# A change to a kernel

A Trainium2 kernel in raw Bass. Each change is traced through the code before it is run; then its result is given, and at the end why.

## The kernel

This version passes the check below. Parts that the changes do not touch are left out, as marked.

~~~python
from contextlib import ExitStack
import numpy as np
import concourse.bass as bass
import concourse.mybir as mybir
F32 = mybir.dt.float32
F16 = mybir.dt.float16
BF16 = mybir.dt.bfloat16
I32 = mybir.dt.int32
ACT = mybir.ActivationFunctionType
ALU = mybir.AluOpType
AX = mybir.AxisListType
B, T, D = 16, 128, 128
TOK = B * T
NH, HD = 16, 8
F = 512
FB = F // 128
R = 16
NI = 64
NK = 8
CT = 8
CH = CT * B
NCH = T // CT
TILE = 512
NT = TOK // TILE
HB = B // 2
NEWTON_FIRST = 2
NEWTON_PER_CHUNK = 2
NEWTON_SCALED = 20
NEWTONS = 28
NEWTON_SCALE = 1.9
GROUPS = ((0, 128), (128, 384), (512, 512), (1024, 512), (1536, 512))
GROUP_AT = {0: 2, 3: 3, 6: 4}
RSQRT_MAGIC = float(0x5f3759df)
RSQRT_STEPS = 3
QMAX = 127.0
ROUND = 12582912.0
def bc(ap, axis, n):
    v = ap.unsqueeze(axis)
    return v.to_broadcast(list(v.shape[:axis]) + [n] + list(v.shape[axis + 1:]))
def build(nc, d, out):
    with ExitStack() as ctx:
        def sb(name, shape, dt=F32):
            return ctx.enter_context(nc.sbuf_tensor(name, shape, dt))
        def sem(name):
            return ctx.enter_context(nc.semaphore(name))
        psum = ctx.enter_context(nc.psum_tensor("psum", [128, 8, 512], F32))
        bank = [psum[:, i, :] for i in range(8)]
        v_dram = [nc.dram_tensor("v_dram" + str(i), (128, 128), F32, kind="Internal").ap() for i in range(2)]
# ... lines 49 to 52 left out
        ident = sb("ident", [128, 128])
# ... lines 54 to 58 left out
        w_ff = sb("w_ff", [128, 2, F])
# ... lines 60 to 91 left out
        kv = sb("kv", [128, 2, 2, CH])
        v_c = sb("v_c", [128, 2, CT, 16])
# ... lines 94 to 98 left out
        prec = sb("prec", [128, NH])
        pt_par = sb("pt_par", [128, 2, 2, CH])
        attn = sb("attn", [128, NH, HD])
        attn_t = sb("attn_t", [128, CH])
        xx = sb("xx", [128, 2, 128])
        dd = sb("dd", [128, 128])
        two_i = sb("two_i", [128, 2, 128])
        exp_warm = sb("exp_warm", [128, 1])
        fro = sb("fro", [128, 4])
        wabs = sb("wabs", [128, 2, F])
        wq = sb("wq", [128, 2, F])
        wq2 = sb("wq2", [128, 2, F])
        wmax = sb("wmax", [128, 2])
# ... lines 112 to 119 left out
        u_pr = sb("u_pr", [128, B])
# ... lines 121 to 156 left out
        add = sb("add", [128, B, 2])
# ... lines 158 to 168 left out
        ld_c, ld_w, ld_u, ld_att, ld_ff, ld_v, ld_rec, ld_l1 = (
            sem(n) for n in ("ld_c", "ld_w", "ld_u", "ld_att", "ld_ff", "ld_v", "ld_rec", "ld_l1"))
        ld_x = [sem("ld_x" + str(g)) for g in range(len(GROUPS))]
        zeros_set, q_setup, h0_set, s_div = (sem(n) for n in ("zeros_set", "q_setup", "h0_set", "s_div"))
        (c_prod, c_sum, c_max, c_sub, c_exp, c_tot, c_rec, c_wts) = (
            sem(n) for n in ("c_prod", "c_sum", "c_max", "c_sub", "c_exp", "c_tot", "c_rec", "c_wts"))
        (w_abs, w_max, w_row, w_top, w_diag, w_spread, w_scale, w_quot, w_err, w_lora, w_effs) = (sem(n) for n in (
            "w_abs", "w_max", "w_row", "w_top", "w_diag", "w_spread", "w_scale", "w_quot", "w_err", "w_lora", "w_effs"))
        (u_1, u_g, u_2, u_w, n_sq, n_fro, n_neg, n_sum, n_rec, n_x0) = (sem(n) for n in (
            "u_1", "u_g", "u_2", "u_w", "n_sq", "n_fro", "n_neg", "n_sum", "n_rec", "n_x0"))
        (s_qin, s_qkv, s_kv, s_qpar, s_kbd, s_v, s_vd, s_vc, s_vbd, s_sc, s_pmax, s_psub, s_exp, s_psum, s_prec,
         s_pt, s_ptb, s_pv, s_att, s_attt, s_attc, s_o, s_res) = (sem(n) for n in (
             "s_qin", "s_qkv", "s_kv", "s_qpar", "s_kbd", "s_v", "s_vd", "s_vc", "s_vbd", "s_sc", "s_pmax",
             "s_psub", "s_exp", "s_psum", "s_prec", "s_pt", "s_ptb", "s_pv", "s_att", "s_attt", "s_attc", "s_o",
             "s_res"))
        (n_t, n_d, n_x, n_ev) = (sem(n) for n in ("n_t", "n_d", "n_x", "n_ev"))
        (f_lg, f_lgc, f_fc, f_ge, f_pr, f_x) = (sem(n) for n in ("f_lg", "f_lgc", "f_fc", "f_ge", "f_pr", "f_x"))
        (split_w, split_b, split_c, r_mm, r_h16, r_h, r_low) = (
            sem(n) for n in ("split_w", "split_b", "split_c", "r_mm", "r_h16", "r_h", "r_low"))
# ... lines 188 to 190 left out
             "u_mm", "u_cp", "s_init", "s_m", "s_red", "s_s", "y_mm", "x_cp", "x_1", "v_inv", "v_out"))
        (g_rmm, g_zmm, g_cmm, g_rs, g_zs, g_oz, g_hs, g_rh16, g_rh, g_rlo, g_zhs, g_h16, g_h, g_hlo) = (
            sem(n) for n in ("g_rmm", "g_zmm", "g_cmm", "g_rs", "g_zs", "g_oz", "g_hs", "g_rh16", "g_rh", "g_rlo",
                             "g_zhs", "g_h16", "g_h", "g_hlo"))
        (y_pe, y_cp, i_mm, i_cp, q_re, q_mm, q_x, w2_set, o_mm, g_mm, g_cp, stored) = (sem(n) for n in (
            "y_pe", "y_cp", "i_mm", "i_cp", "q_re", "q_mm", "q_x", "w2_set", "o_mm", "g_mm", "g_cp", "stored"))
        block = ctx.enter_context(nc.Block())
        @block.sync
        def _(sp):
            def load_x(g):
                first, n = GROUPS[g]
                at = slice(first, first + n)
                sp.dma_start(x_all[:, at], d["x"][:, at]).then_inc(ld_x[g], 16)
            load_x(0)
            for dst, src in ((w_qkv[:, :, :], "w_qkv"), (kmask[:, :], "kmask"), (w_o[:, :], "w_o"),
                             (vmask[:, :], "vmask")):
                sp.dma_start(dst, d[src]).then_inc(ld_att, 16)
            load_x(1)
            for dst, src in ((c2_w[:, :, :], "c2_w"), (c2_b[:, :], "c2_b")):
                sp.dma_start(dst, d[src]).then_inc(ld_u, 16)
            load_x(2)
            load_x(3)
            load_x(4)
            sp.dma_start(w_ff[:, :, :], d["w_ff"]).then_inc(ld_w, 16)
            for dst, src in ((a_ff[:, :], "a_ff"), (b_ff[:, :], "b_ff"), (bias_ff[:, :], "bias_ff")):
                sp.dma_start(dst, d[src]).then_inc(ld_ff, 16)
            sp.dma_start(w_rec[:, :, :], d["w_rec"]).then_inc(ld_rec, 16)
            for dst, src in ((w_rnn[:, :], "w_rnn"), (w_ax[:, :, :], "w_ax"),
                             (w_out2[:, :], "w_out2"), (v_ri[:, :, :], "v_ri"), (h0_ri[:, :], "h0_ri"),
                             (w_gx[:, :, :], "w_gx"), (b_gx[:, :, :], "b_gx"), (b_rnn[:, :], "b_rnn"), (w_q[:, :], "w_q"),
                             (b_q[:, :], "b_q"), (w_in[:, :], "w_in"), (b_in[:, :], "b_in"), (w1[:, :], "w1"),
                             (b1[:, :], "b1"), (w2[:, :], "w2"), (b2[:, :], "b2"), (w_y[:, :], "w_y"),
                             (b_y[:, :], "b_y")):
                sp.dma_start(dst, d[src]).then_inc(ld_l1, 16)
            for c in range(NCH):
                par = c % 2
                sp.wait_ge(s_v, c + 1)
                if c >= 2:
                    sp.wait_ge(s_vc, 128 * (c - 1))
                sp.dma_start(v_dram[par], kv[:, par, 1, :]).then_inc(s_vd, 16)
                sp.wait_ge(s_vd, 16 * (c + 1))
                if c >= 2:
                    sp.wait_ge(s_vbd, c - 1)
                for e in range(8):
                    sp.dma_start(v_c[16 * e:16 * e + 16, par, :, :],
                                 v_dram[par][:, 16 * e:16 * e + 16].rearrange("(o k) x -> k o x", o=CT)).then_inc(s_vc, 16)
            with sp.Fori(0, NCH // 2) as p:
                sp.wait_ge(q_x, 2 * p + 2)
                sp.dma_start(out[:, bass.ds(p * 2 * CH, 2 * CH)],
                             x_all[:, bass.ds(p * 2 * CH, 2 * CH)]).then_inc(stored, 16)
            sp.wait_ge(stored, 16 * (NCH // 2))
        W_LOADS, U_LOADS, ATT_LOADS, FF_LOADS, V_LOADS, L1_LOADS = 16 * 1, 16 * 2, 16 * 5, 16 * 3, 16 * 2, 16 * 18
        @block.gpsimd
        def _(pool):
# ... lines 245 to 265 left out
            def split_biases(step):
# ... lines 267 to 269 left out
                elif step == 1:
                    pool.tensor_tensor(b_r1[:, :, :], b_gx[:, :, :], b_s[:, 0, :, :], ALU.subtract).then_inc(split_b, 1)
                elif step == 2:
                    pool.tensor_copy(b_s[:, 1, :, :], b_r1[:, :, :]).then_inc(split_b, 1)
                else:
                    pool.tensor_tensor(b_s[:, 2, :, :], b_r1[:, :, :], b_s[:, 1, :, :], ALU.subtract).then_inc(split_b, 1)
                pool.wait_ge(split_b, step + 2)
            def k_heads(c, par):
                pool.wait_ge(s_kv, c + 1)
                if not (isinstance(c, int) and c < 2):
                    pool.wait_ge(s_sc, c - 1)
                pool.tensor_tensor(kbd[:, par, :, :, :],
                                   bc(kv[:, par, 0, :].rearrange("p (o s) -> p o s", o=CT), 2, 8),
                                   bc(bc(kmask[:, :], 1, CT), 3, 16), ALU.mult).then_inc(s_kbd, 1)
                pool.wait_ge(s_kbd, c + 1)
            def v_heads(c, par):
                pool.wait_ge(s_vc, 128 * (c + 1))
                if c >= 2:
                    pool.wait_ge(s_pv, c - 1)
                pool.tensor_tensor(vbd[:, par, :, :, :], bc(v_c[:, par, :, :].rearrange("p o (h e) -> p (o h) e", h=2), 2, 8),
                                   bc(bc(vmask[:, :], 1, 2 * CT), 3, 8), ALU.mult).then_inc(s_vbd, 1)
                pool.wait_ge(s_vbd, c + 1)
            def attention(c, par, front, back, ahead, ahead2):
                if ahead:
# ... lines 294 to 301 left out
                    split_biases(c - 8)
            pool.wait_ge(ld_att, ATT_LOADS)
            k_heads(0, 0)
            run_attention(pool, attention)
        ZEROS = 8
        def cond_psum(g):
            return bank[5 if g >= 2 else g][:, 0:GROUPS[g][1]]
        def fc_psum(t, k):
            return bank[(1, 0, 2, 3)[k]] if t == 0 else bank[2 + k % 2]
        def proj_psum(t):
            return bank[6] if 0 < t < NT - 1 else bank[7]
        FFN_AT = ({1: (2, 3), 2: (4, 5), 3: (6, 7)}, {5: (0,), 6: (1,)})
        RELU_AT = ({0: (6,), 1: (7,)}, {4: (0,), 5: (1, 2), 6: (3, 4), 7: (5,)})
        def gate(w, par):
            return bank[2 * par + w % 2][:, CH * (w // 2):CH * (w // 2) + CH]
        @block.tensor
        def _(pe):
            pe.wait_ge(zeros_set, 1)
            def cond_sum(g):
                first, n = GROUPS[g]
                pe.wait_ge(c_prod, g + 1)
                pe.matmul(cond_psum(g), ones[:, :], prod[:, first:first + n], start=True, stop=True).then_inc(c_sum, 1)
            def element_logits(step):
                if step == 0:
                    pe.wait_ge(ld_u, U_LOADS)
                    pe.wait_ge(c_sub, 1)
                    pe.matmul(bank[0][:, 0:B], c2_w[:, 0, :], cond[:, :], start=True, stop=True).then_inc(u_1, 1)
                else:
                    pe.wait_ge(u_g, 1)
                    pe.matmul(bank[0][:, B:2 * B], c2_w[:, 1, :], u_c2[:, :], start=True, stop=True).then_inc(u_2, 1)
            def weight_max(step):
                if step == 0:
                    pe.wait_ge(w_max, 1)
                    pe.matmul(bank[0][0:2, 0:128], wmax[:, :], ident[:, :], start=True, stop=True).then_inc(w_row, 1)
                else:
                    pe.wait_ge(w_diag, 1)
                    pe.matmul(bank[0][:, 128:130], ones[0:2, :], wdiag[:, :], start=True, stop=True).then_inc(w_spread, 1)
            pe.wait_ge(ld_c, 16)
            cond_sum(0)
            pe.wait_ge(n_fro, 1)
            pe.matmul(bank[7][:, 0:1], ones[:, :], fro[:, 0:1], start=True, stop=True).then_inc(n_sum, 1)
            def low_rank(part):
                pe.wait_ge(ld_ff, FF_LOADS)
                if part == 0:
                    pe.wait_ge(w_scale, 1)
                    pe.matmul(bank[0][:, :], a_ff[:, 0:128], b_ff[:, 0:F], start=True, stop=True).then_inc(w_lora, 1)
                else:
                    for k in range(FB):
                        mm = pe.matmul(bank[1][:, 128 * k:128 * k + 128], a_ff[:, 128 + 128 * k:256 + 128 * k],
                                       b_ff[:, F:F + 128], start=True, stop=True)
                    mm.then_inc(w_lora, 1)
            def newton_t(n):
                if n >= NEWTONS:
                    return
                if n == 0:
                    pe.wait_ge(n_x0, 1)
                else:
                    pe.wait_ge(n_ev, n)
                pe.matmul(bank[7][:, 0:128], a_t[:, :], xx[:, 0, :], start=True, stop=True).then_inc(n_t, 1)
            def newton_x(n):
                if n >= NEWTONS:
                    return
                pe.wait_ge(n_d, n + 1)
                pe.matmul(bank[7][:, 128:256], xx[:, 1, :], dd[:, :], start=True, stop=True)
                pe.matmul(bank[7][:, 256:384], dd[:, :], xx[:, 1, :], start=True, stop=True).then_inc(n_x, 1)
            def qkv(c, par):
                pe.wait_ge(s_qin, c + 1)
                if not (isinstance(c, int) and c == 0):
                    pe.wait_ge(s_qpar, 2 * c)
                for i in range(2):
                    pe.matmul(bank[4][:, 128 * i:128 * i + 128], w_qkv[:, i, :], qin[:, par, :], start=True, stop=True)
                pe.matmul(bank[4][:, 256:384], qin[:, par, :], w_qkv[:, 2, :], start=True, stop=True).then_inc(s_qkv, 1)
            def ff_logits(t):
                pe.wait_ge(s_res, NCH // NT * (t + 1))
                if t == 0:
                    pe.wait_ge(w_effs, 1)
                else:
                    pe.wait_ge(f_lgc, t)
# ... lines 380 to 382 left out
            def attn_o(b):
                pe.wait_ge(s_attc, b + 1)
                pe.matmul(bank[6][:, 256:384], w_o[:, :], attn_t[:, :], start=True, stop=True).then_inc(s_o, 1)
            def attention(c, par, front, back, ahead, ahead2):
                n, odd, b = NEWTON_FIRST + NEWTON_PER_CHUNK * c, 1 - par, c - 1
                if front:
                    pe.wait_ge(s_kbd, c + 1)
                    pe.wait_ge(s_qpar, 2 * c + 2)
                if back:
                    if c - 1 in GROUP_AT:
                        pe.wait_ge(c_sub, GROUP_AT[c - 1] + 1)
                    pe.wait_ge(s_exp, c)
                    for h in range(2):
                        mm = pe.transpose(bank[5][:, 128 * h:128 * h + 128], probs[:, 8 * h:8 * h + 8, :], ident[:, :])
                    mm.then_inc(s_pt, 1)
                if front:
                    for g in range(4):
                        for h in range(2):
                            for o in range(2):
                                mm = pe.matmul(psum[32 * g:32 * g + 32, 2 + h, 0:128],
                                               q_par[64 * h:64 * h + 64, par, o, 32 * g:32 * g + 32],
                                               kbd[64 * h:64 * h + 64, par, 2 * g + o, :, :],
                                               start=(o == 0), stop=(o == 1))
                    mm.then_inc(s_sc, 1)
                if not (isinstance(c, int) and c < 2):
                    attn_o(c - 2)
                newton_x(n - 1)
                if ahead:
                    qkv(c + 1, odd)
                if c in (6, 7):
                    weight_max(c - 6)
                if c == 0:
                    element_logits(1)
                if c in (NCH - 4, NCH - 3):
                    low_rank(c - NCH + 4)
                if c == NCH - 2:
                    ff_logits(0)
                if c == NCH - 1:
                    ff_fc(0, 0)
                if not front:
# ... lines 423 to 426 left out
                if back:
                    pe.wait_ge(s_ptb, 2 * c)
                    pe.wait_ge(s_vbd, c)
                if c >= 2:
                    pe.wait_ge(s_res, c - 1)
# ... lines 432 to 436 left out
                                               pt_par[:, o, h, 32 * g:32 * g + 32],
                                               vbd[:, odd, 2 * (2 * g + o) + h, :, :],
                                               start=(o == 0), stop=(o == 1))
                    mm.then_inc(s_pv, 1)
                if not front:
                    ff_fc(0, 3)
                if c in GROUP_AT:
                    cond_sum(GROUP_AT[c])
                if front:
                    newton_t(n + 1)
                if c == NCH - 1:
                    ff_fc(0, 1)
                if back:
                    pe.wait_ge(s_att, c)
                    pe.transpose(bank[6][:, 128:256], attn[:, :, :], ident[:, :]).then_inc(s_attt, 1)
                if not front:
                    ff_proj(0, 0)
                    ff_proj(0, 1)
                    attn_o(c - 1)
            def ff_fc(t, k):
                pe.wait_ge(f_lgc, t + 1)
                if t == 0:
                    if k == 0:
                        pe.wait_ge(w_effs, 2)
                    if k == 2:
                        pe.wait_ge(s_psub, NCH)
                else:
                    pe.wait_ge(f_ge, FB * t + k - 1)
                pe.matmul(fc_psum(t, k)[:, :], w_eff[:, 0, 128 * k:128 * k + 128], logits[:, t % 2, :],
                          start=True, stop=True).then_inc(f_fc, 1)
# ... lines 467 to 510 left out
            def bias(ps, w, first):
                for part in range(3):
                    pe.matmul(ps, b_s[:, part, w, :], ones_b[:, :], start=(first and part == 0), stop=False,
                              skip_group_check=True)
            def rnn_in(k, par):
                pe.matmul(bank[5][:, CH * par:CH * par + CH], w_rnn[:, :], x_all[:, bass.ds(k * CH, CH)],
                          start=True, stop=False, skip_group_check=True)
            def gate_x(w, par, c):
                pe.matmul(gate(w, par), w_gx[:, w, :], x_all[:, bass.ds(c * CH, CH)], start=False,
                          stop=False, skip_group_check=True)
# ... lines 521 to 527 left out
            def nothing():
                pass
# ... lines 530 to 536 left out
            def scan_y(parts):
                for w in parts:
                    mm = pe.matmul(bank[6][:, 0:CH], g_out[:, w, :], s_all[:, w, :, :], start=(w == 0), stop=(w == 2))
                if 2 in parts:
                    mm.then_inc(y_mm, 1)
# ... lines 542 to 635 left out
        def _(act):
# ... lines 637 to 642 left out
            def element_gelu():
                act.wait_ge(ld_u, U_LOADS)
                act.wait_ge(u_1, 1)
                act.activation(u_c2[:, :], bank[0][:, 0:B], ACT.Gelu, bias=c2_b[:, 0:1]).then_inc(u_g, 1)
                act.activation(exp_warm[:, :], ones[:, 0:1], ACT.Exp)
            def cond_exp(g):
                first, n = GROUPS[g]
                act.wait_ge(c_sub, g + 1)
                act.activation(wts[:, first:first + n], prod[:, first:first + n], ACT.Exp,
                               scale=float(D) ** -0.5).then_inc(c_exp, 1)
            def newton_ev(n):
                if n >= NEWTONS:
                    return
                act.wait_ge(n_x, n + 1)
                act.activation(xx[:, :, :], bank[7][:, 128:384], ACT.Copy).then_inc(n_ev, 1)
            def q_parts(c, par):
                for o in range(2):
                    src = bank[4][:, 0:CH].rearrange("p (g o s) -> p g o s", g=4, o=2)[:, :, o, :]
                    dst = q_par[:, par, o, :].rearrange("p (g o s) -> p g o s", g=4, o=2)[:, :, o, :]
                    act.activation(dst, src, ACT.Copy).then_inc(s_qpar, 1)
            def kv_parts(c, par):
                if not (isinstance(c, int) and c < 2):
                    act.wait_ge(s_kbd, c - 1)
                    act.wait_ge(s_vd, 16 * (c - 1))
                act.wait_ge(s_qkv, c + 1)
                act.activation(kv[:, par, 0, :], bank[4][:, 128:256], ACT.Copy).then_inc(s_kv, 1)
                act.activation(kv[:, par, 1, :].rearrange("p (n h e) -> p h n e", n=8, h=2),
                               bank[4][:, 256:384].rearrange("p (h n e) -> p h n e", h=2, n=8), ACT.Copy).then_inc(s_v, 1)
            def attention(c, par, front, back, ahead, ahead2):
                n, odd = NEWTON_FIRST + NEWTON_PER_CHUNK * c, 1 - par
# ... lines 673 to 679 left out
                if front:
                    act.wait_ge(s_psub, c + 1)
                    if back:
                        act.wait_ge(s_psum, c)
                    act.activation(probs[:, :, :], pshift[:, :, :], ACT.Exp, scale=HD ** -0.5).then_inc(s_exp, 1)
                if ahead:
                    kv_parts(c + 1, odd)
# ... lines 687 to 691 left out
                    ff_gelu(0, 1)
                if back:
                    act.wait_ge(s_attt, c)
                    act.activation(attn_t[:, :], bank[6][:, 128:256], ACT.Copy).then_inc(s_attc, 1)
                if c in GROUP_AT:
                    cond_exp(GROUP_AT[c])
                if c == 4:
                    act.wait_ge(ld_w, W_LOADS)
                    act.activation(wabs[:, :, :], w_ff[:, :, :], ACT.Abs).then_inc(w_abs, 1)
            cond_exp(0)
            act.wait_ge(zeros_set, ZEROS)
            kv_parts(0, 0)
            q_parts(0, 0)
            newton_ev(0)
            cond_exp(1)
            element_gelu()
            def ff_gelu(t, k):
                act.wait_ge(f_fc, FB * t + k + 1)
                if t == 0 and k == 0:
                    act.wait_ge(ld_ff, FF_LOADS)
                if t >= 2 and k == 0:
                    act.wait_ge(f_pr, t - 1)
                act.activation(g_ff[:, t % 2, k, :], fc_psum(t, k)[:, :], ACT.Gelu,
                               bias=bias_ff[:, k:k + 1]).then_inc(f_ge, 1)
# ... lines 716 to 718 left out
            def ff_step(t, j):
                if 2 <= j < 2 + FB:
                    ff_gelu(t, j - 2)
            act.wait_ge(ld_l1, L1_LOADS)
            act.wait_ge(h0_set, 2)
            def square_step(c1, i):
                act.wait_ge(a_y, (RSQRT_STEPS + 1) * c1 + i + 1)
                act.activation(rsq_t[:, :, :], rsq[:, :, :], ACT.Square).then_inc(a_yy, 1)
# ... lines 727 to 792 left out
                        for kk in RELU_AT[par].get(j, ()):
                            act.activation(relu[:, kk, :], s_ff[:, :], ACT.Relu, bias=b1[:, kk:kk + 1],
                                           scale=w1[:, kk:kk + 1]).then_inc(q_re, 1)
            run_ticks(act, tick)
        @block.vector
        def _(dve):
            def weights_max():
                dve.wait_ge(w_abs, 1)
                dve.wait_ge(ld_w, W_LOADS)
                dve.tensor_reduce(wmax[:, :], wabs[:, :, :], AX.X, ALU.max).then_inc(w_max, 1)
            def weights_top():
                dve.wait_ge(w_row, 1)
                dve.tensor_reduce(wtop[:, :], bank[0][0:2, 0:128], AX.X, ALU.max).then_inc(w_top, 1)
                dve.wait_ge(w_top, 1)
                dve.tensor_scalar(wdiag[:, :], ident[0:2, 0:2], wtop[:, 0:1], None, ALU.mult).then_inc(w_diag, 1)
            def weights_scale():
                dve.wait_ge(w_spread, 1)
                top = bank[0][:, 128:130]
                dve.tensor_scalar(wrem[:, 0, :], top, 1.0 / QMAX, None, ALU.mult).then_inc(s_div, 1)
                dve.wait_ge(s_div, 1)
                dve.scalar_tensor_tensor(wrem[:, 1, :], wrem[:, 0, :], -QMAX - 1, top, ALU.mult, ALU.add).then_inc(s_div, 1)
                dve.wait_ge(s_div, 2)
                dve.tensor_tensor(wrem[:, 2, :], wrem[:, 1, :], wrem[:, 0, :], ALU.add).then_inc(s_div, 1)
                dve.wait_ge(s_div, 3)
                dve.scalar_tensor_tensor(wscale[:, :], wrem[:, 2, :], 1.0 / QMAX, wrem[:, 0, :],
                                         ALU.mult, ALU.add).then_inc(w_scale, 1)
                dve.wait_ge(w_scale, 1)
                dve.reciprocal(winv[:, :], wscale[:, :]).then_inc(s_div, 1)
                dve.wait_ge(s_div, 4)
            def weights_quant(step):
                if step == 0:
                    for k in range(2):
                        dve.tensor_scalar(wq[:, k, :], w_ff[:, k, :], winv[:, k:k + 1], None, ALU.mult).then_inc(w_quot, 1)
                elif step == 1:
                    dve.wait_ge(w_quot, 2)
                    dve.tensor_scalar(wq2[:, :, :], wq[:, :, :], ROUND, ROUND, ALU.add, ALU.subtract).then_inc(q_setup, 1)
                elif step == 2:
                    dve.wait_ge(q_setup, 2)
                    dve.tensor_scalar(wq[:, :, :], wq2[:, :, :], -QMAX - 1, QMAX, ALU.max, ALU.min).then_inc(q_setup, 1)
                elif step == 3:
                    dve.wait_ge(q_setup, 3)
                    for k in range(2):
                        dve.scalar_tensor_tensor(wq2[:, k, :], wq[:, k, :], wscale[:, k:k + 1], w_ff[:, k, :],
                                                 ALU.mult, ALU.subtract).then_inc(w_err, 1)
                else:
                    dve.wait_ge(w_err, 2)
                    dve.tensor_tensor(wq[:, :, :], w_ff[:, :, :], wq2[:, :, :], ALU.add).then_inc(q_setup, 1)
            def weights_eff(k):
                dve.wait_ge(q_setup, 4)
                dve.wait_ge(w_lora, k + 1)
                dve.scalar_tensor_tensor(w_eff[:, k, :], bank[k][:, :], 2.0, wq[:, k, :],
                                         ALU.mult, ALU.add).then_inc(w_effs, 1)
            def newton_norm():
                dve.wait_ge(ld_v, V_LOADS)
                dve.tensor_tensor(dd[:, :], a_n[:, :], a_n[:, :], ALU.mult).then_inc(n_sq, 1)
                dve.wait_ge(n_sq, 1)
                dve.tensor_reduce(fro[:, 0:1], dd[:, :], AX.X, ALU.add).then_inc(n_fro, 1)
                dve.tensor_scalar(a_n[0:64, 64:128], a_n[0:64, 64:128], -1.0, None, ALU.mult).then_inc(n_neg, 1)
                dve.tensor_scalar(a_t[64:128, 0:64], a_t[64:128, 0:64], -1.0, None, ALU.mult).then_inc(n_neg, 1)
            def by_b(ap):
                return ap.rearrange("p (t b) -> p t b", b=B)
            def group(g):
                first, n = GROUPS[g]
                return slice(first, first + n), slice(first // B, (first + n) // B), n // B
            def cond_prod(g):
                at, _, n = group(g)
                dve.wait_ge(ld_x[g], 16)
                dve.tensor_tensor(by_b(prod[:, at]), by_b(x_all[:, at]), bc(cond[:, :], 1, n),
                                  ALU.mult).then_inc(c_prod, 1)
            def cond_shift(g):
                at, times, _ = group(g)
                dve.wait_ge(c_sum, g + 1)
                dve.tensor_reduce(smax[:, times], by_b(cond_psum(g)), AX.X, ALU.max).then_inc(c_max, 1)
                dve.wait_ge(c_max, g + 1)
                dve.tensor_tensor(by_b(prod[:, at]), by_b(cond_psum(g)), bc(smax[:, times], 2, B),
                                  ALU.subtract).then_inc(c_sub, 1)
            def cond_norm(g):
                at, times, _ = group(g)
                dve.wait_ge(c_exp, g + 1)
                wt = by_b(wts[:, at])
                dve.tensor_reduce(ssum[:, times], wt, AX.X, ALU.add).then_inc(c_tot, 1)
                dve.wait_ge(c_tot, g + 1)
                dve.reciprocal(srec[:, times], ssum[:, times]).then_inc(c_rec, 1)
                dve.wait_ge(c_rec, g + 1)
                dve.tensor_tensor(wt, wt, bc(srec[:, times], 2, B), ALU.mult).then_inc(c_wts, 1)
            def newton_d(n):
                if n >= NEWTONS:
                    return
                scaled = n < NEWTON_SCALED
                dve.wait_ge(n_t, n + 1)
                dve.scalar_tensor_tensor(dd[:, :], bank[7][:, 0:128], -NEWTON_SCALE if scaled else -1.0,
                                         two_i[:, 0 if scaled else 1, :], ALU.mult, ALU.add).then_inc(n_d, 1)
            def q_in(c, par):
                if c in (4, 8, 12):
                    dve.wait_ge(c_wts, 2 + c // 4)
                dve.tensor_tensor(qin[:, par, :], x_all[:, bass.ds(c * CH, CH)], wts[:, bass.ds(c * CH, CH)],
                                  ALU.mult).then_inc(s_qin, 1)
            def attn_out(b):
                dve.wait_ge(s_prec, b + 1)
                dve.wait_ge(s_pv, b + 1)
                dve.tensor_tensor(attn[:, :, :], bank[6][:, 0:128].rearrange("p (h e) -> p h e", h=NH),
                                  bc(prec[:, :], 2, HD), ALU.mult).then_inc(s_att, 1)
            def residual(b):
                dve.wait_ge(s_o, b + 1)
                xb = x_all[:, bass.ds(b * CH, CH)]
                dve.tensor_tensor(xb, bank[6][:, 256:384], xb, ALU.add).then_inc(s_res, 1)
            def ff_in(t):
                dve.wait_ge(f_lg, t + 1)
                if t >= 2:
                    dve.wait_ge(f_fc, FB * (t - 1))
                dve.tensor_tensor(by_b(logits[:, t % 2, :]), by_b(bank[0][:, :]), bc(u_pr[:, :], 1, TILE // B),
                                  ALU.add).then_inc(f_lgc, 1)
            def attention(c, par, front, back, ahead, ahead2):
# ... lines 906 to 911 left out
                if front:
                    dve.wait_ge(s_sc, c + 1)
                    sc = psum[:, 2:4, 0:128].rearrange("p k (h t) -> p k h t", h=8)
                    dve.tensor_reduce(pmax[:, :].rearrange("p (k h) -> p k h", k=2), sc, AX.X, ALU.max).then_inc(s_pmax, 1)
                if back:
                    dve.wait_ge(s_psum, c)
                    dve.reciprocal(prec[:, :], psumr[:, :]).then_inc(s_prec, 1)
                if front:
                    dve.wait_ge(s_pmax, c + 1)
                    dve.tensor_tensor(pshift[:, :, :].rearrange("p (k h) t -> p k h t", k=2), sc,
                                      bc(pmax[:, :].rearrange("p (k h) -> p k h", k=2), 3, 16),
                                      ALU.subtract).then_inc(s_psub, 1)
                if not (isinstance(c, int) and c < 2):
                    residual(c - 2)
                if front:
                    newton_d(n)
                if back:
                    attn_out(c - 1)
                if c == NCH - 2:
                    dve.wait_ge(u_w, 1)
                    ff_in(0)
                if not front:
                    residual(c - 1)
                if c in GROUP_AT:
                    cond_shift(GROUP_AT[c])
                if front:
                    newton_d(n + 1)
                if 8 <= c < 13:
                    weights_quant(c - 8)
                if c + 1 in GROUP_AT:
                    cond_prod(GROUP_AT[c + 1])
                if c - 1 in GROUP_AT:
                    cond_norm(GROUP_AT[c - 1])
                if c in (NCH - 4, NCH - 3):
                    weights_eff(c - NCH + 4)
                if c == 0:
                    dve.wait_ge(u_2, 1)
                    dve.tensor_copy(u_pr[:, :], bank[0][:, B:2 * B]).then_inc(u_w, 1)
                if c == 5:
                    weights_max()
                if c == 6:
                    weights_top()
                if c == 7:
                    weights_scale()
                if isinstance(c, int) and c == NCH - 3:
                    dve.tensor_copy(c_hi[:, :], cond[:, :]).then_inc(split_c, 1)
                    dve.wait_ge(split_c, 1)
                    dve.tensor_tensor(c_lo[:, :], cond[:, :], c_hi[:, :], ALU.subtract).then_inc(split_c, 1)
            dve.wait_ge(ld_c, 16)
            cond_prod(0)
# ... lines 962 to 968 left out
            dve.reciprocal(fro[:, 1:2], bank[7][:, 0:1]).then_inc(n_rec, 1)
            dve.wait_ge(n_rec, 1)
            dve.wait_ge(n_neg, 2)
            dve.tensor_scalar(xx[:, 0, :], a_t[:, :], fro[:, 1:2], 2.0, ALU.mult, ALU.mult)
            dve.tensor_scalar(xx[:, 1, :], a_n[:, :], fro[:, 1:2], 2.0, ALU.mult, ALU.mult).then_inc(n_x0, 1)
            dve.wait_ge(ld_att, ATT_LOADS)
            dve.tensor_scalar(two_i[:, 0, :], ident[:, :], 2 * NEWTON_SCALE, None, ALU.mult)
            dve.tensor_scalar(two_i[:, 1, :], ident[:, :], 2.0, None, ALU.mult).then_inc(q_setup, 1)
            dve.wait_ge(q_setup, 1)
            newton_d(0)
            cond_shift(1)
            dve.wait_ge(zeros_set, ZEROS)
            cond_norm(1)
            newton_d(1)
# ... lines 983 to 986 left out
            def ff_out(t):
                dve.wait_ge(f_pr, t + 1)
                xt = x_all[:, TILE * t:TILE * t + TILE]
                dve.scalar_tensor_tensor(xt, proj_psum(t)[:, :], bias_ff[:, FB:FB + 1], xt,
                                         ALU.add, ALU.add).then_inc(f_x, 1)
            dve.wait_ge(ld_l1, L1_LOADS)
            dve.tensor_copy(h0_3[:, 1:3], h0_ri[:, :]).then_inc(h0_set, 1)
            dve.tensor_scalar(h0_3[:, 0:1], h0_ri[:, 1:2], -1.0, None, ALU.mult).then_inc(h0_set, 1)
            ff_out(0)
            def ff_step(t, j):
                if j == 0 and t >= 2:
                    ff_out(t - 1)
                if j == 0:
                    ff_in(t)
# ... lines 1001 to 1014 left out
            def magnitude(c1):
                dve.wait_ge(a_sq, c1 + 1)
                dve.tensor_tensor(mag[:, :, :], ax2[:, :, 0, :], ax2[:, :, 1, :], ALU.add).then_inc(a_mag, 1)
            def rsqrt_guess(c1):
                dve.wait_ge(a_mag, c1 + 1)
                dve.tensor_scalar(rsq[:, :, :].bitcast(I32), mag[:, :, :].bitcast(I32), -0.5, RSQRT_MAGIC,
                                  ALU.mult, ALU.add).then_inc(a_y, 1)
            def rsqrt_u(c1, i):
                dve.wait_ge(a_yy, RSQRT_STEPS * c1 + i + 1)
                dve.scalar_tensor_tensor(rsq_u[:, :, :], rsq_t[:, :, :], -0.5, mag[:, :, :],
                                         ALU.mult, ALU.mult).then_inc(a_myy, 1)
            def rsqrt_y(c1, i):
                dve.wait_ge(a_myy, RSQRT_STEPS * c1 + i + 1)
                dve.scalar_tensor_tensor(rsq[:, :, :], rsq_u[:, :, :], 1.5, rsq[:, :, :],
                                         ALU.add, ALU.mult).then_inc(a_y, 1)
            def scan_root(c1):
                dve.wait_ge(a_y, (RSQRT_STEPS + 1) * (c1 + 1))
                dve.tensor_tensor(root[:, :, :], mag[:, :, :], rsq[:, :, :], ALU.mult).then_inc(a_root, 1)
            def scan_inputs(c1, par):
                dve.wait_ge(a_root, c1 + 1)
                dve.wait_ge(a_cp, c1 + 1)
                dve.tensor_tensor(xc[:, par, 1:3, 1:CT + 1, :].rearrange("p c t b -> p c (t b)"), ax[:, 1, :, :],
                                  bc(root[:, 1, :], 1, 2), ALU.mult).then_inc(a_xc, 1)
            def a_denominator(c1):
                dve.wait_ge(a_mag, c1 + 1)
                dve.tensor_scalar(den_a[:, :], mag[:, 0, :], 1.0, None, ALU.add).then_inc(a_den, 1)
            def a_inverse(c1, half):
                dve.wait_ge(a_den, c1 + 1)
                at = slice(NI // 2 * half, NI // 2 * half + NI // 2)
                dve.reciprocal(inv_a[:, at], den_a[:, at]).then_inc(a_inv, 1)
            def gate_factor(c1):
                dve.wait_ge(a_inv, 2 * c1 + 2)
                dve.tensor_tensor(fac_a[:, :], root[:, 0, :], inv_a[:, :], ALU.mult).then_inc(a_fac, 1)
# ... lines 1048 to 1055 left out
            def scan_start(c2):
                dve.wait_ge(u_cp, c2 + 1)
                dve.tensor_tensor(s_w[:, :, :], s_end[:, :, :], u_first[:, :, :], ALU.add).then_inc(s_init, 1)
                dve.wait_ge(s_init, c2 + 1)
                dve.wait_ge(a_a4, c2 + 1)
# ... lines 1061 to 1073 left out
            def result(pair, half):
                dve.wait_ge(q_mm, pair + 1)
                at = bass.ds(pair * 2 * CH + half * CH, CH)
                dve.scalar_tensor_tensor(x_all[:, at], bank[7][:, 256 + CH * half:256 + CH * half + CH], b_y[:, 0:1],
                                         x_all[:, at], ALU.add, ALU.add).then_inc(q_x, 1)
            def scan_all(c2, h):
                dve.wait_ge(s_m, CT * c2 + CT)
                rows = slice(64 * h, 64 * h + 64)
                m = m3[rows, :, :, :].rearrange("p (t b) c k -> p k c t b", t=CT)
                dve.tensor_tensor(s_all[rows, 0:2, :, HB * h:HB * h + HB], m[:, 0], m[:, 1], ALU.add).then_inc(s_s, 1)
# ... lines 1084 to 1195 left out
def run_attention(eng, attention):
    def one(c):
        attention(c, c % 2, c < NCH, c >= 1, c + 1 < NCH, c + 2 < NCH)
    for c in range(NCH + 1):
        one(c)
def run_ticks(eng, tick):
    def one(k):
        tick(k, k % 2, k < NCH, 1 <= k <= NCH, 2 <= k <= NCH + 1, 3 <= k <= NCH + 2, 4 <= k <= NCH + 3,
             5 <= k <= NCH + 4, (k - 5) // 2)
    for k in range(7):
        one(k)
    with eng.Fori(1, NCH // 2 - 3) as i:
        tick(2 * i + 5, 1, True, True, True, True, True, True, i)
        tick(2 * i + 6, 0, True, True, True, True, True, True, i)
    for k in range(NCH - 1, NCH + 5):
        one(k)
def kernel(**inputs):
# ... lines 1213 to 1262 left out
    d = {k: nc.dram_tensor("in_" + k, v.shape, mybir.dt.from_np(v.dtype), kind="ExternalInput").ap()
         for k, v in arrays.items()}
    out = nc.dram_tensor("out_t", (D, TOK), F32, kind="ExternalOutput").ap()
# ... lines 1266 to 1269 left out
~~~

## The check

Each version is built for the chip and then run in the instruction-level simulator with its race detector on. The run must end, and the outputs must be finite and agree with the reference within bounds. A version can fail by a data race, a semaphore race, a deadlock, NaN or inf, wrong values, a read of memory that it has not written, or a refusal by the build. The simulator fills memory that was never written with NaN and refuses most reads of bytes that still belong to an earlier tile. The race detector takes semaphore waits and drains, with what follows from them, as order. Queue order serves between TensorE's matmuls and transposes, except in the row-tile case below; on another engine it does not order a compute instruction's write after an earlier compute instruction's read, whatever the distance. It also counts as data races, when nothing orders them, two engines on one PSUM bank and 32-partition quadrant, reads included; two matmuls from different row tiles of one tiling mode into one bank and quadrant; and two Pool instructions in which different Q7 cores both read or both write the same 16 partitions, the cores being counted from each operand's start partition. A wait on an engine's compute instruction covers its earlier compute instructions. Most reads of SBUF or PSUM bytes last written under another tensor's name are refused, padding included.

## Change 1, to the kernel above

~~~diff
--- before.py
+++ after.py
@@ -25,9 +25,9 @@
 HB = B // 2
 NEWTON_FIRST = 2
 NEWTON_PER_CHUNK = 2
-NEWTON_SCALED = 20
-NEWTONS = 28
-NEWTON_SCALE = 1.9
+NEWTON_SCALES = (1.9, 1.68, 1.3, 1.0)
+NEWTON_COUNTS = (20, 1, 1, 4)
+NEWTONS = sum(NEWTON_COUNTS)
 GROUPS = ((0, 128), (128, 384), (512, 512), (1024, 512), (1536, 512))
 GROUP_AT = {0: 2, 3: 3, 6: 4}
 RSQRT_MAGIC = float(0x5f3759df)
@@ -102,7 +102,7 @@
         attn_t = sb("attn_t", [128, CH])
         xx = sb("xx", [128, 2, 128])
         dd = sb("dd", [128, 128])
-        two_i = sb("two_i", [128, 2, 128])
+        two_i = sb("two_i", [128, len(NEWTON_SCALES), 128])
         exp_warm = sb("exp_warm", [128, 1])
         fro = sb("fro", [128, 4])
         wabs = sb("wabs", [128, 2, F])
@@ -172,13 +172,13 @@
         zeros_set, q_setup, h0_set, s_div = (sem(n) for n in ("zeros_set", "q_setup", "h0_set", "s_div"))
         (c_prod, c_sum, c_max, c_sub, c_exp, c_tot, c_rec, c_wts) = (
             sem(n) for n in ("c_prod", "c_sum", "c_max", "c_sub", "c_exp", "c_tot", "c_rec", "c_wts"))
-        (w_abs, w_max, w_row, w_top, w_diag, w_spread, w_scale, w_quot, w_err, w_lora, w_effs) = (sem(n) for n in (
-            "w_abs", "w_max", "w_row", "w_top", "w_diag", "w_spread", "w_scale", "w_quot", "w_err", "w_lora", "w_effs"))
+        (w_abs, w_max, w_row, w_top, w_diag, w_spread, w_scale, w_quot, w_round, w_err, w_lora, w_effs) = (sem(n) for n in (
+            "w_abs", "w_max", "w_row", "w_top", "w_diag", "w_spread", "w_scale", "w_quot", "w_round", "w_err", "w_lora", "w_effs"))
         (u_1, u_g, u_2, u_w, n_sq, n_fro, n_neg, n_sum, n_rec, n_x0) = (sem(n) for n in (
             "u_1", "u_g", "u_2", "u_w", "n_sq", "n_fro", "n_neg", "n_sum", "n_rec", "n_x0"))
-        (s_qin, s_qkv, s_kv, s_qpar, s_kbd, s_v, s_vd, s_vc, s_vbd, s_sc, s_pmax, s_psub, s_exp, s_psum, s_prec,
+        (s_qin, s_qkv, s_kv, s_qpar, s_kbd, s_v, s_vd0, s_vc0, s_vd, s_vc, s_vbd, s_sc, s_pmax, s_psub, s_exp, s_psum, s_prec,
          s_pt, s_ptb, s_pv, s_att, s_attt, s_attc, s_o, s_res) = (sem(n) for n in (
-             "s_qin", "s_qkv", "s_kv", "s_qpar", "s_kbd", "s_v", "s_vd", "s_vc", "s_vbd", "s_sc", "s_pmax",
+             "s_qin", "s_qkv", "s_kv", "s_qpar", "s_kbd", "s_v", "s_vd0", "s_vc0", "s_vd", "s_vc", "s_vbd", "s_sc", "s_pmax",
              "s_psub", "s_exp", "s_psum", "s_prec", "s_pt", "s_ptb", "s_pv", "s_att", "s_attt", "s_attc", "s_o",
              "s_res"))
         (n_t, n_d, n_x, n_ev) = (sem(n) for n in ("n_t", "n_d", "n_x", "n_ev"))
@@ -194,6 +194,10 @@
                              "g_zhs", "g_h16", "g_h", "g_hlo"))
         (y_pe, y_cp, i_mm, i_cp, q_re, q_mm, q_x, w2_set, o_mm, g_mm, g_cp, stored) = (sem(n) for n in (
             "y_pe", "y_cp", "i_mm", "i_cp", "q_re", "q_mm", "q_x", "w2_set", "o_mm", "g_mm", "g_cp", "stored"))
+        def v_blocks(queue, par, landed):
+            for e in range(8):
+                queue.dma_start(v_c[16 * e:16 * e + 16, par, :, :],
+                                v_dram[par][:, 16 * e:16 * e + 16].rearrange("(o k) x -> k o x", o=CT)).then_inc(landed, 16)
         block = ctx.enter_context(nc.Block())
         @block.sync
         def _(sp):
@@ -222,18 +226,18 @@
                              (b1[:, :], "b1"), (w2[:, :], "w2"), (b2[:, :], "b2"), (w_y[:, :], "w_y"),
                              (b_y[:, :], "b_y")):
                 sp.dma_start(dst, d[src]).then_inc(ld_l1, 16)
-            for c in range(NCH):
+            for c in range(1, NCH):
                 par = c % 2
                 sp.wait_ge(s_v, c + 1)
-                if c >= 2:
-                    sp.wait_ge(s_vc, 128 * (c - 1))
+                if c == 2:
+                    sp.wait_ge(s_vc0, 128)
+                if c >= 3:
+                    sp.wait_ge(s_vc, 128 * (c - 2))
                 sp.dma_start(v_dram[par], kv[:, par, 1, :]).then_inc(s_vd, 16)
-                sp.wait_ge(s_vd, 16 * (c + 1))
+                sp.wait_ge(s_vd, 16 * c)
                 if c >= 2:
                     sp.wait_ge(s_vbd, c - 1)
-                for e in range(8):
-                    sp.dma_start(v_c[16 * e:16 * e + 16, par, :, :],
-                                 v_dram[par][:, 16 * e:16 * e + 16].rearrange("(o k) x -> k o x", o=CT)).then_inc(s_vc, 16)
+                v_blocks(sp, par, s_vc)
             with sp.Fori(0, NCH // 2) as p:
                 sp.wait_ge(q_x, 2 * p + 2)
                 sp.dma_start(out[:, bass.ds(p * 2 * CH, 2 * CH)],
@@ -283,7 +287,10 @@
                                    bc(bc(kmask[:, :], 1, CT), 3, 16), ALU.mult).then_inc(s_kbd, 1)
                 pool.wait_ge(s_kbd, c + 1)
             def v_heads(c, par):
-                pool.wait_ge(s_vc, 128 * (c + 1))
+                if c == 0:
+                    pool.wait_ge(s_vc0, 128)
+                else:
+                    pool.wait_ge(s_vc, 128 * c)
                 if c >= 2:
                     pool.wait_ge(s_pv, c - 1)
                 pool.tensor_tensor(vbd[:, par, :, :, :], bc(v_c[:, par, :, :].rearrange("p o (h e) -> p (o h) e", h=2), 2, 8),
@@ -305,7 +312,7 @@
             run_attention(pool, attention)
         ZEROS = 8
         def cond_psum(g):
-            return bank[5 if g >= 2 else g][:, 0:GROUPS[g][1]]
+            return bank[min(g, 1)][:, 0:GROUPS[g][1]]
         def fc_psum(t, k):
             return bank[(1, 0, 2, 3)[k]] if t == 0 else bank[2 + k % 2]
         def proj_psum(t):
@@ -320,6 +327,8 @@
             def cond_sum(g):
                 first, n = GROUPS[g]
                 pe.wait_ge(c_prod, g + 1)
+                if g >= 2:
+                    pe.wait_ge(c_sub, g)
                 pe.matmul(cond_psum(g), ones[:, :], prod[:, first:first + n], start=True, stop=True).then_inc(c_sum, 1)
             def element_logits(step):
                 if step == 0:
@@ -331,7 +340,7 @@
                     pe.matmul(bank[0][:, B:2 * B], c2_w[:, 1, :], u_c2[:, :], start=True, stop=True).then_inc(u_2, 1)
             def weight_max(step):
                 if step == 0:
-                    pe.wait_ge(w_max, 1)
+                    pe.wait_ge(w_max, 2)
                     pe.matmul(bank[0][0:2, 0:128], wmax[:, :], ident[:, :], start=True, stop=True).then_inc(w_row, 1)
                 else:
                     pe.wait_ge(w_diag, 1)
@@ -389,8 +398,6 @@
                     pe.wait_ge(s_kbd, c + 1)
                     pe.wait_ge(s_qpar, 2 * c + 2)
                 if back:
-                    if c - 1 in GROUP_AT:
-                        pe.wait_ge(c_sub, GROUP_AT[c - 1] + 1)
                     pe.wait_ge(s_exp, c)
                     for h in range(2):
                         mm = pe.transpose(bank[5][:, 128 * h:128 * h + 128], probs[:, 8 * h:8 * h + 8, :], ident[:, :])
@@ -409,10 +416,12 @@
                 newton_x(n - 1)
                 if ahead:
                     qkv(c + 1, odd)
-                if c in (6, 7):
-                    weight_max(c - 6)
+                if c in (6, 8):
+                    weight_max(c // 8)
                 if c == 0:
                     element_logits(1)
+                if c in GROUP_AT:
+                    cond_sum(GROUP_AT[c])
                 if c in (NCH - 4, NCH - 3):
                     low_rank(c - NCH + 4)
                 if c == NCH - 2:
@@ -440,8 +449,6 @@
                     mm.then_inc(s_pv, 1)
                 if not front:
                     ff_fc(0, 3)
-                if c in GROUP_AT:
-                    cond_sum(GROUP_AT[c])
                 if front:
                     newton_t(n + 1)
                 if c == NCH - 1:
@@ -663,7 +670,10 @@
             def kv_parts(c, par):
                 if not (isinstance(c, int) and c < 2):
                     act.wait_ge(s_kbd, c - 1)
-                    act.wait_ge(s_vd, 16 * (c - 1))
+                    if c == 2:
+                        act.wait_ge(s_vd0, 16)
+                    else:
+                        act.wait_ge(s_vd, 16 * (c - 2))
                 act.wait_ge(s_qkv, c + 1)
                 act.activation(kv[:, par, 0, :], bank[4][:, 128:256], ACT.Copy).then_inc(s_kv, 1)
                 act.activation(kv[:, par, 1, :].rearrange("p (n h e) -> p h n e", n=8, h=2),
@@ -695,16 +705,20 @@
                     act.activation(attn_t[:, :], bank[6][:, 128:256], ACT.Copy).then_inc(s_attc, 1)
                 if c in GROUP_AT:
                     cond_exp(GROUP_AT[c])
-                if c == 4:
+                if c == 1:
                     act.wait_ge(ld_w, W_LOADS)
                     act.activation(wabs[:, :, :], w_ff[:, :, :], ACT.Abs).then_inc(w_abs, 1)
             cond_exp(0)
             act.wait_ge(zeros_set, ZEROS)
             kv_parts(0, 0)
+            act.wait_ge(s_v, 1)
+            act.dma_start(v_dram[0], kv[:, 0, 1, :]).then_inc(s_vd0, 16)
             q_parts(0, 0)
             newton_ev(0)
             cond_exp(1)
             element_gelu()
+            act.wait_ge(s_vd0, 16)
+            v_blocks(act, 0, s_vc0)
             def ff_gelu(t, k):
                 act.wait_ge(f_fc, FB * t + k + 1)
                 if t == 0 and k == 0:
@@ -796,10 +810,10 @@
             run_ticks(act, tick)
         @block.vector
         def _(dve):
-            def weights_max():
+            def weights_max(k):
                 dve.wait_ge(w_abs, 1)
                 dve.wait_ge(ld_w, W_LOADS)
-                dve.tensor_reduce(wmax[:, :], wabs[:, :, :], AX.X, ALU.max).then_inc(w_max, 1)
+                dve.tensor_reduce(wmax[:, k:k + 1], wabs[:, k, :], AX.X, ALU.max).then_inc(w_max, 1)
             def weights_top():
                 dve.wait_ge(w_row, 1)
                 dve.tensor_reduce(wtop[:, :], bank[0][0:2, 0:128], AX.X, ALU.max).then_inc(w_top, 1)
@@ -825,20 +839,20 @@
                         dve.tensor_scalar(wq[:, k, :], w_ff[:, k, :], winv[:, k:k + 1], None, ALU.mult).then_inc(w_quot, 1)
                 elif step == 1:
                     dve.wait_ge(w_quot, 2)
-                    dve.tensor_scalar(wq2[:, :, :], wq[:, :, :], ROUND, ROUND, ALU.add, ALU.subtract).then_inc(q_setup, 1)
+                    dve.tensor_scalar(wq2[:, :, :], wq[:, :, :], ROUND, ROUND, ALU.add, ALU.subtract).then_inc(w_round, 1)
                 elif step == 2:
-                    dve.wait_ge(q_setup, 2)
-                    dve.tensor_scalar(wq[:, :, :], wq2[:, :, :], -QMAX - 1, QMAX, ALU.max, ALU.min).then_inc(q_setup, 1)
+                    dve.wait_ge(w_round, 1)
+                    dve.tensor_scalar(wq[:, :, :], wq2[:, :, :], -QMAX - 1, QMAX, ALU.max, ALU.min).then_inc(w_round, 1)
                 elif step == 3:
-                    dve.wait_ge(q_setup, 3)
+                    dve.wait_ge(w_round, 2)
                     for k in range(2):
                         dve.scalar_tensor_tensor(wq2[:, k, :], wq[:, k, :], wscale[:, k:k + 1], w_ff[:, k, :],
                                                  ALU.mult, ALU.subtract).then_inc(w_err, 1)
                 else:
                     dve.wait_ge(w_err, 2)
-                    dve.tensor_tensor(wq[:, :, :], w_ff[:, :, :], wq2[:, :, :], ALU.add).then_inc(q_setup, 1)
+                    dve.tensor_tensor(wq[:, :, :], w_ff[:, :, :], wq2[:, :, :], ALU.add).then_inc(w_round, 1)
             def weights_eff(k):
-                dve.wait_ge(q_setup, 4)
+                dve.wait_ge(w_round, 3)
                 dve.wait_ge(w_lora, k + 1)
                 dve.scalar_tensor_tensor(w_eff[:, k, :], bank[k][:, :], 2.0, wq[:, k, :],
                                          ALU.mult, ALU.add).then_inc(w_effs, 1)
@@ -878,10 +892,16 @@
             def newton_d(n):
                 if n >= NEWTONS:
                     return
-                scaled = n < NEWTON_SCALED
+                s = sum(n >= sum(NEWTON_COUNTS[:i]) for i in range(1, len(NEWTON_COUNTS)))
                 dve.wait_ge(n_t, n + 1)
-                dve.scalar_tensor_tensor(dd[:, :], bank[7][:, 0:128], -NEWTON_SCALE if scaled else -1.0,
-                                         two_i[:, 0 if scaled else 1, :], ALU.mult, ALU.add).then_inc(n_d, 1)
+                if s:
+                    dve.wait_ge(q_setup, len(NEWTON_SCALES))
+                dve.scalar_tensor_tensor(dd[:, :], bank[7][:, 0:128], -NEWTON_SCALES[s],
+                                         two_i[:, s, :], ALU.mult, ALU.add).then_inc(n_d, 1)
+            def newton_tables(part):
+                for s in range(1, len(NEWTON_SCALES)) if part else (0,):
+                    dve.tensor_scalar(two_i[:, s, :], ident[:, :], 2 * NEWTON_SCALES[s], None,
+                                      ALU.mult).then_inc(q_setup, 1)
             def q_in(c, par):
                 if c in (4, 8, 12):
                     dve.wait_ge(c_wts, 2 + c // 4)
@@ -925,6 +945,27 @@
                     residual(c - 2)
                 if front:
                     newton_d(n)
+                if c in GROUP_AT:
+                    cond_shift(GROUP_AT[c])
+                if c == 0:
+                    dve.wait_ge(u_2, 1)
+                    dve.tensor_copy(u_pr[:, :], bank[0][:, B:2 * B]).then_inc(u_w, 1)
+                if c == 1:
+                    newton_tables(1)
+                if c - 1 in GROUP_AT:
+                    cond_norm(GROUP_AT[c - 1])
+                if c + 1 in GROUP_AT:
+                    cond_prod(GROUP_AT[c + 1])
+                if c in (2, 5):
+                    weights_max(c // 5)
+                if c == 6:
+                    weights_top()
+                if c == 8:
+                    weights_scale()
+                if 8 <= c < 13:
+                    weights_quant(c - 8)
+                if c in (NCH - 3, NCH - 2):
+                    weights_eff(c - NCH + 3)
                 if back:
                     attn_out(c - 1)
                 if c == NCH - 2:
@@ -932,27 +973,8 @@
                     ff_in(0)
                 if not front:
                     residual(c - 1)
-                if c in GROUP_AT:
-                    cond_shift(GROUP_AT[c])
                 if front:
                     newton_d(n + 1)
-                if 8 <= c < 13:
-                    weights_quant(c - 8)
-                if c + 1 in GROUP_AT:
-                    cond_prod(GROUP_AT[c + 1])
-                if c - 1 in GROUP_AT:
-                    cond_norm(GROUP_AT[c - 1])
-                if c in (NCH - 4, NCH - 3):
-                    weights_eff(c - NCH + 4)
-                if c == 0:
-                    dve.wait_ge(u_2, 1)
-                    dve.tensor_copy(u_pr[:, :], bank[0][:, B:2 * B]).then_inc(u_w, 1)
-                if c == 5:
-                    weights_max()
-                if c == 6:
-                    weights_top()
-                if c == 7:
-                    weights_scale()
                 if isinstance(c, int) and c == NCH - 3:
                     dve.tensor_copy(c_hi[:, :], cond[:, :]).then_inc(split_c, 1)
                     dve.wait_ge(split_c, 1)
@@ -972,8 +994,7 @@
             dve.tensor_scalar(xx[:, 0, :], a_t[:, :], fro[:, 1:2], 2.0, ALU.mult, ALU.mult)
             dve.tensor_scalar(xx[:, 1, :], a_n[:, :], fro[:, 1:2], 2.0, ALU.mult, ALU.mult).then_inc(n_x0, 1)
             dve.wait_ge(ld_att, ATT_LOADS)
-            dve.tensor_scalar(two_i[:, 0, :], ident[:, :], 2 * NEWTON_SCALE, None, ALU.mult)
-            dve.tensor_scalar(two_i[:, 1, :], ident[:, :], 2.0, None, ALU.mult).then_inc(q_setup, 1)
+            newton_tables(0)
             dve.wait_ge(q_setup, 1)
             newton_d(0)
             cond_shift(1)
~~~

### Trace

1. Hunks in order.
- Constants: two Newton scales become four, counts (20,1,1,4), NEWTONS 28 to 26.
- `two_i` grows from 2 to 4 slots of 128 fp32.
- New semaphores `w_round`, `s_vd0`, `s_vc0`; new helper `v_blocks`.
- SP: value loop starts at c = 1, with rebased `s_vd` and `s_vc` counts.
- Pool: `v_heads` waits `s_vc0` for chunk 0, otherwise `s_vc` at 128*c.
- `cond_psum`: groups 2 to 4 go from bank 5 to bank 1; `cond_sum` gains a `c_sub` wait and moves earlier.
- PE: `w_max` count 2, `weight_max` at c = 6 and 8, the `c_sub` wait before the bank 5 transposes removed.
- ACT: `kv_parts` counts, Abs at c = 1, chunk 0 DMAs issued from ACT.
- DVE: split `weights_max`, `w_round` in place of `q_setup`, new `newton_d` and `newton_tables`, reordered attention body, `weights_eff` at c = 13 and 14.

2. Newton index. `s = sum(n >= sum(NEWTON_COUNTS[:i]) ...)` has thresholds 20, 21, 22: n = 0..19 gives s = 0, 20 gives 1, 21 gives 2, 22..25 gives 3. The last index, 3, fits `two_i`.

3. Are 26 steps enough? On an eigenvalue L of the product, a step gives s*L*(2-L). The start `a_t*2/fro` gives L = 2*sigma^2/fro. Each singular value of the [re,-im;im,re] form occurs twice, so L is at most 1. Under 1.9 small values grow about 3.8 times a step, 20 times over (about 4e11), and settle into [0.361, 1.9]. Step 1.68 sends 1.9 to 0.319 and the top to 1.68. Step 1.3 sends 0.319 to 0.697, 1.68 to 0.699, the top to 1.3. Errors |1-L| of 0.303 then become 0.092, 0.0084, 7e-5, 5e-9. The shorter schedule reaches fp32 accuracy.

4. Table readiness. `newton_tables(0)` raises `q_setup` to 1 and `newton_d(0)` follows a wait for it. `newton_tables(1)` at c = 1 adds 3, total 4; `newton_d` with s > 0 waits for 4, first at n = 20, which is c = 9. Each slot is written once. The quantiser's `q_setup` increments moved to `w_round`, so no foreign increment can meet the 4 among printed lines. The final inverse code is left out; its use of NEWTONS or `two_i` cannot be judged.

5. Does dropping n = 26, 27 (c = 12) remove an order something needs? DVE at c = 12 still waits `s_sc` 13. PE issues those scores after its `s_exp` 12 wait and after its chunk 11 `s_att` wait. That orders the rewrites of `prec`, `pmax` and `pshift` after their old reads. `weights_quant(4)` has its own `w_err` 2 wait.

6. Chunk 0 values. ACT writes kv slot 0, waits `s_v` 1, stores to v_dram[0] with `s_vd0`, later waits 16 and issues eight block loads, 8*16 = 128 on `s_vc0`. The wait between store and loads is the full DMA count, which the Trainium skill's DMA page requires for reading what an earlier DMA wrote. Pool's `v_heads(0)` waits 128.

7. SP trips. c = 1: `s_v` 2, store to v_dram[1], `s_vd` 16 = 16*1, blocks bring `s_vc` to 128. c = 2: `s_vc0` 128 frees v_dram[0], store, `s_vd` 32, `s_vbd` 1 frees v_c slot 0. c = 3: `s_vc` 128 means chunk 1 blocks done, which used v_dram[1]. c = 15: `s_vc` 128*13, chunks 1..13; `s_vd` 240 = 15 stores. `v_heads(1)` waits 128, `v_heads(15)` waits 1920 = 15*128. Totals match.

8. kv reuse. `kv_parts(2)` waits `s_vd0` 16, store of chunk 0. `kv_parts(3)` waits `s_vd` 16, store of chunk 1; `kv_parts(4)` waits 32, store of chunk 2. Exact.

9. Can `s_vc` 128 be met by a mixture of chunk 1 and chunk 2 blocks? SP issues chunk 2's blocks without a wait on `s_vc` for chunk 1's, but after the full `s_vd` count of chunk 2's store, which is queued behind chunk 1's blocks. Both sets come from the SP queue. The earlier kernel had this same pattern between successive chunks on this semaphore, first with chunks 0 and 1. The change introduces no second queue on it, since ACT's blocks have their own semaphore. The new code keeps that order, and the detector accepted the same pattern on that queue.

10. Bank 1 reuse. `cond_sum(2)` at c = 0 waits `c_sub` 2 (`cond_shift(1)`, before the loop), `cond_sum(3)` waits 3 (DVE c = 0), `cond_sum(4)` waits 4 (DVE c = 3). Each write of bank 1 follows the last DVE read. `cond_prod(3)` at c = 2 and `cond_prod(4)` at c = 5 precede the sums at 3 and 6. The producer call for group 2 is in unprinted setup. `low_rank(1)` writes bank 1 at c = 13, after `w_scale`, which DVE raises at c = 8 behind `cond_shift(4)`.

11. Bank 5 without the `c_sub` wait: no condition group uses it now. The transposes at c+1 follow PE's `s_ptb` 2c wait at c, which covers the copies out.

12. Bank 0. PE's `element_logits(1)` follows `u_g`; DVE copies `u_pr` after `u_2`. PE writes bank 0 next at c = 6 after `w_max` 2, and DVE raises those at c = 2 and 5, after `u_pr`. Does a wait on the later reduce cover the copy? A wait on a compute instruction covers the engine's earlier compute instructions. Step 1 at c = 8 waits `w_diag`, itself after `w_top`; `weights_scale` reads after `w_spread`; `low_rank(0)` at c = 12 waits `w_scale`. All ordered.

13. Cycles from the earlier DVE placement. c = 0: DVE waits `c_sum` 3 and `u_2`; PE issues both before any wait on DVE's later c = 0 work. c = 1: `cond_norm(2)` waits `c_exp` 3, at the end of ACT c = 0, fed by `c_sub` 3 of DVE c = 0. c = 4: `c_exp` 4 comes after ACT's `s_attt` 3, fed by `attn_out(2)` at DVE c = 3. c = 6: `weights_top` needs `w_row`, issued by PE before that trip's `s_att` wait. c = 7: `c_exp` 5 needs `s_attt` 6, fed by DVE c = 6. c = 8: `w_spread` needs only `w_diag`. No cycle in printed lines; the position of `newton_t(n)` is left out, but `cond_sum` does not wait on `newton_d(n)`.

14. `q_in(4)`, `(8)`, `(12)` need `c_wts` 3, 4, 5, now raised at c = 1, 4, 7, before the chunks are prepared even two ahead.

15. Quantiser: `w_round` 1, 2, 3 replace `q_setup` 2, 3, 4 one for one. Each `wmax` column is written before PE's wait for 2. Abs at c = 1 waits `ld_w`, and SP issues that load without waits.

16. `weights_eff(0)` at c = 13 follows `w_lora` 1 from PE c = 12. PE c = 14 `ff_logits(0)` waits `w_effs` 1, met in DVE c = 13. `weights_eff(1)` at c = 14 needs `w_lora` 2 from PE c = 13, and PE c = 15 waits `w_effs` 2. `ff_in(0)` follows on DVE with `f_lg` from PE c = 14. No loop.

17. Build: `two_i` adds 1 KiB per partition; three semaphores join about 150 named or plausible ones, under the 256 on the core, of which some are reserved. Plain fp32 DMAs from ACT are legal.

18. No fault emerges. The riskiest new access is bank 1 shared by groups 1 to 4, closed by `pe.wait_ge(c_sub, g)`; the rebased `s_vc` counts come next, then the unseen inverse code. The forecast is a pass.

Verdict before the run: it passes the check (chance of passing: 80 in 100).

### Result

The version passed the check. It also gave the right result on a Trainium2 chip.

## Why change 1 passed

A near version failed with a semaphore race:

~~~text
SemaphoreRace: SP (I-89) increments semaphore 154:s_vc from 128 to 144 and is not ordered after Pool (I-317)'s wait for it >= 128, which can be met by Activation (I-3908) (incremented it to 16), Activation (I-3909) (incremented it to 32), Activation (I-3910) (incremented it to 48), Activation (I-3911) (incremented it to 64), Activation (I-3912) (incremented it to 80), Activation (I-3913) (incremented it to 96), Activation (I-3914) (incremented it to 112), Activation (I-3915) (incremented it to 128) and also by Activation (I-3909) (incremented it to 32), Activation (I-3910) (incremented it to 48), Activation (I-3911) (incremented it to 64), Activation (I-3912) (incremented it to 80), Activati [cut]
~~~

From that version to this one (the hunks that bear on the fault; one other is left out):

~~~diff
--- before.py
+++ after.py
@@ -177,7 +177,7 @@
         (u_1, u_g, u_2, u_w, n_sq, n_fro, n_neg, n_sum, n_rec, n_x0) = (sem(n) for n in (
             "u_1", "u_g", "u_2", "u_w", "n_sq", "n_fro", "n_neg", "n_sum", "n_rec", "n_x0"))
-        (s_qin, s_qkv, s_kv, s_qpar, s_kbd, s_v, s_vd, s_vc, s_vbd, s_sc, s_pmax, s_psub, s_exp, s_psum, s_prec,
+        (s_qin, s_qkv, s_kv, s_qpar, s_kbd, s_v, s_vd0, s_vc0, s_vd, s_vc, s_vbd, s_sc, s_pmax, s_psub, s_exp, s_psum, s_prec,
          s_pt, s_ptb, s_pv, s_att, s_attt, s_attc, s_o, s_res) = (sem(n) for n in (
-             "s_qin", "s_qkv", "s_kv", "s_qpar", "s_kbd", "s_v", "s_vd", "s_vc", "s_vbd", "s_sc", "s_pmax",
+             "s_qin", "s_qkv", "s_kv", "s_qpar", "s_kbd", "s_v", "s_vd0", "s_vc0", "s_vd", "s_vc", "s_vbd", "s_sc", "s_pmax",
              "s_psub", "s_exp", "s_psum", "s_prec", "s_pt", "s_ptb", "s_pv", "s_att", "s_attt", "s_attc", "s_o",
              "s_res"))
@@ -195,8 +195,8 @@
         (y_pe, y_cp, i_mm, i_cp, q_re, q_mm, q_x, w2_set, o_mm, g_mm, g_cp, stored) = (sem(n) for n in (
             "y_pe", "y_cp", "i_mm", "i_cp", "q_re", "q_mm", "q_x", "w2_set", "o_mm", "g_mm", "g_cp", "stored"))
-        def v_blocks(queue, c, par):
+        def v_blocks(queue, par, landed):
             for e in range(8):
                 queue.dma_start(v_c[16 * e:16 * e + 16, par, :, :],
-                                v_dram[par][:, 16 * e:16 * e + 16].rearrange("(o k) x -> k o x", o=CT)).then_inc(s_vc, 16)
+                                v_dram[par][:, 16 * e:16 * e + 16].rearrange("(o k) x -> k o x", o=CT)).then_inc(landed, 16)
         block = ctx.enter_context(nc.Block())
         @block.sync
@@ -230,11 +230,13 @@
                 par = c % 2
                 sp.wait_ge(s_v, c + 1)
-                if c >= 2:
-                    sp.wait_ge(s_vc, 128 * (c - 1))
+                if c == 2:
+                    sp.wait_ge(s_vc0, 128)
+                if c >= 3:
+                    sp.wait_ge(s_vc, 128 * (c - 2))
                 sp.dma_start(v_dram[par], kv[:, par, 1, :]).then_inc(s_vd, 16)
-                sp.wait_ge(s_vd, 16 * (c + 1))
+                sp.wait_ge(s_vd, 16 * c)
                 if c >= 2:
                     sp.wait_ge(s_vbd, c - 1)
-                v_blocks(sp, c, par)
+                v_blocks(sp, par, s_vc)
             with sp.Fori(0, NCH // 2) as p:
                 sp.wait_ge(q_x, 2 * p + 2)
@@ -286,5 +288,8 @@
                 pool.wait_ge(s_kbd, c + 1)
             def v_heads(c, par):
-                pool.wait_ge(s_vc, 128 * (c + 1))
+                if c == 0:
+                    pool.wait_ge(s_vc0, 128)
+                else:
+                    pool.wait_ge(s_vc, 128 * c)
                 if c >= 2:
                     pool.wait_ge(s_pv, c - 1)
@@ -705,11 +713,11 @@
             kv_parts(0, 0)
             act.wait_ge(s_v, 1)
-            act.dma_start(v_dram[0], kv[:, 0, 1, :]).then_inc(s_vd, 16)
+            act.dma_start(v_dram[0], kv[:, 0, 1, :]).then_inc(s_vd0, 16)
             q_parts(0, 0)
             newton_ev(0)
             cond_exp(1)
             element_gelu()
-            act.wait_ge(s_vd, 16)
-            v_blocks(act, 0, 0)
+            act.wait_ge(s_vd0, 16)
+            v_blocks(act, 0, s_vc0)
             def ff_gelu(t, k):
                 act.wait_ge(f_fc, FB * t + k + 1)
~~~

The easiest place to break is the value path, which now has two issuing queues: ACT moves chunk 0, SP moves chunks 1 to 15. In this version ACT's eight block loads count on `s_vc0` (`v_blocks(act, 0, s_vc0)`), and Pool's `v_heads(0)` waits `pool.wait_ge(s_vc0, 128)`. SP's loads count alone on `s_vc`, with rebased waits `128 * c` and `128 * (c - 2)`.

The near version put both queues on `s_vc`. SP reaches chunk 1's blocks without waiting for chunk 0's. The message shows Pool's wait for 128 met by Activation I-3908 to I-3915, or by a set that starts at I-3909. The rest is cut; the missing increment is likely an SP block such as I-89. One of chunk 0's blocks (I-3908, which the second set leaves out) could then still be in flight when Pool reads `v_c`.

The deciding rule lies behind the message: an increment that a wait did not count must be ordered after the wait or after the increments that the wait counted. The Trainium skill's DMA page gives the physical ground: two DMAs in flight on one semaphore can fill each other's count.

Chunks 1 and 2 still share `s_vc` from SP alone, but SP issues chunk 2's blocks only after the full `s_vd` count of chunk 2's store, which is queued behind chunk 1's blocks. The detector accepted that order, as it did in the kernel before the change. The chip run was right.

The trace in hindsight. The forecast was right. Steps 6, 7 and 9 decided it: ACT's blocks "have their own semaphore", and the counts recount to 128 for chunk 0, 16 * 15 = 240 on `s_vd` and 128 * 15 = 1920 on `s_vc`. Step 18 ranked bank 1 reuse first, although the near failure lay in the semaphore split that step 9 had closed. The pass settles, for the simulator, the left-out position of `newton_t(n)` (step 13), the unprinted `cond_prod` call for group 2 (step 10), the unseen inverse code (step 4) and the estimated semaphore total (step 17).

To carry over. When part of a DMA stream moves to another issuing queue, check whether increments from both queues can meet the same wait; if nothing orders the uncounted ones after the wait or after the increments it counted, add such an order or give each queue its own semaphore, with every wait on both rebased.
